# A change to a kernel

A Trainium2 kernel in raw Bass. Each change is traced through the code before it is run; then its result is given, and at the end why.

## The inputs

From the reference program:

~~~python
kernel_name = 'mk_gnn_ffn_d4_gnn_r8_38f386'
~~~

The reference program's inputs, by name, type and shape:

~~~text
x: float32 [6250, 256]
src: int32 [100000]
dst: int32 [100000]
edge_weight: float32 [100000]
L0_ffn_gate_w: float32 [256, 8]
L0_ffn_gate_b: float32 [8]
L0_ffn_w1: float32 [8, 256, 1024]
L0_ffn_b1: float32 [8, 1024]
L0_ffn_w2: float32 [8, 1024, 256]
L0_ffn_b2: float32 [8, 256]
L1_gnn_W: float32 [256, 256]
L1_gnn_a_left: float32 [8, 32]
L1_gnn_a_right: float32 [8, 32]
L1_ffn_weight: float32 [256, 256]
L1_ffn_bias: float32 [256]
L2_gnn_W: float32 [256, 256]
L2_gnn_b: float32 [256]
L2_gnn_bn_w: float32 [256]
L2_gnn_bn_b: float32 [256]
L2_ffn_gate_w: float32 [256, 8]
L2_ffn_gate_b: float32 [8]
L2_ffn_W1: float32 [8, 256, 512]
L2_ffn_b1: float32 [8, 512]
L2_ffn_W2: float32 [8, 512, 256]
L2_ffn_b2: float32 [8, 256]
L3_gnn_W_gcn: float32 [256, 64]
L3_gnn_b_gcn: float32 [64]
L3_gnn_g0: float32 [64]
L3_gnn_beta0: float32 [64]
L3_gnn_W1: float32 [64, 256]
L3_gnn_a_src1: float32 [4, 64]
L3_gnn_a_dst1: float32 [4, 64]
L3_gnn_b1: float32 [256]
L3_gnn_g1: float32 [256]
L3_gnn_beta1: float32 [256]
L3_gnn_W2: float32 [256, 256]
L3_gnn_a_src2: float32 [4, 64]
L3_gnn_a_dst2: float32 [4, 64]
L3_gnn_b2: float32 [256]
L3_gnn_g2: float32 [256]
L3_gnn_beta2: float32 [256]
L3_ffn_Wg: float32 [256, 8]
L3_ffn_bg: float32 [8]
L3_ffn_W1: float32 [8, 256, 512]
L3_ffn_b1: float32 [8, 512]
L3_ffn_W2: float32 [8, 512, 256]
L3_ffn_b2: float32 [8, 256]
~~~

## The kernel

This version passes the check below. Parts that the changes do not touch are left out, as marked.

~~~python
import numpy as np
import concourse.bass as bass
from concourse import mybir
from contextlib import ExitStack
F32 = mybir.dt.float32
BF16 = mybir.dt.bfloat16
I32 = mybir.dt.int32
ALU = mybir.AluOpType
ACT = mybir.ActivationFunctionType
AX = mybir.AxisListType
DVE, PE, ACTE, SPE = mybir.EngineType.DVE, mybir.EngineType.PE, mybir.EngineType.Activation, mybir.EngineType.SP
P = 128
N_NODES, D, N_EDGES = 6250, 256, 100000
NT = -(-N_NODES // P)
GROUP = 7
# ... lines 16 to 24 left out
BIG = 1e30
# ... lines 26 to 41 left out
    def sb(self, name, shape, dt=F32):
        return self.stack.enter_context(self.nc.sbuf_tensor(f"{self.name}_{name}", shape, dt))
    def ps(self, name, shape, dt=F32):
        return self.stack.enter_context(self.nc.psum_tensor(f"{self.name}_{name}", shape, dt))
    def sem(self, name):
        self.sems.append(self.nc.alloc_semaphore(f"{self.name}_{name}"))
        return self.sems[-1]
class Chain:
    def __init__(self, eng, sem, base=0):
        self.eng, self.sem, self.base, self.n = eng, sem, base, 0
    def do(self, ins, wait=True):
        ins.then_inc(self.sem, 1)
        self.n += 1
        if wait:
            self.eng.wait_ge(self.sem, self.base + self.n)
def by_two(eng, n, body):
    with eng.Fori(0, n // 2) as i:
        body(2 * i, 0)
        body(2 * i + 1, 1)
    if n % 2:
        body(n - 1, 0)
def dram_view(ap, offset, dims):
    return bass.AP(tensor=ap.tensor, offset=offset, ap=[list(d) for d in dims])
def registers(nc, engine, values, most, waited):
    if waited:
        _, loaded = nc.values_load_multi_w_load_instructions(values, engines=(engine,), min_val=0, max_val=most)
    else:
        _, loaded = nc.values_load_multi_w_load_instructions(values, engines=(engine,), min_val=0, max_val=most,
                                                             skip_runtime_bounds_check_because="the program has made them itself, in this range")
# ... lines 71 to 88 left out
            def _(dv):
                nc.vector.memset(g.x[:, NT - 1, :], 0.0).then_inc(pad, 1)
                dv.wait_ge(seq, 1)
                nc.vector.tensor_copy(g.iota[:, :], iota_i[:, :]).then_inc(placed, 1)
# ... lines 93 to 98 left out
        self.start, self.start_next, self.not_first, self.not_last, self.seen, self.seen_b, self.tmp = (
            ph.sb(n, [P, NC, J], BF16) for n in ("start", "start_next", "not_first", "not_last", "seen", "seen_b", "edge_tmp"))
# ... lines 101 to 103 left out
        self.more, self.more_to, self.more_from = ph.sb("more", [1, NC]), ph.sb("more_to", [1, NC]), ph.sb("more_from", [1, NC])
# ... lines 105 to 107 left out
        self.tri = ph.sb("tri", [NT, NT])
# ... lines 109 to 111 left out
        self.block, self.block_i, self.part_i, self.chunk_i = (
            ph.sb("block", [P, NT]), ph.sb("block_i", [P, NT], I32), ph.sb("part_i", [P, NT], I32), ph.sb("chunk_i", [P, NT], I32))
# ... lines 114 to 116 left out
        bank = ph.ps("p_edge", [P, 512])
# ... lines 118 to 164 left out
        V, n = self.nc.vector, self.BLOCKS
# ... lines 166 to 173 left out
        V, ch = self.nc.vector, Chain(dv, self.ops)
        self.ch = ch
# ... lines 176 to 185 left out
        V, ch, around = self.nc.vector, self.ch, self.around
# ... lines 187 to 199 left out
        V, ch = self.nc.vector, self.ch
# ... lines 201 to 214 left out
        V, ch = self.nc.vector, self.ch
# ... lines 216 to 224 left out
        ch.do(V.scalar_tensor_tensor(out=self.rest_of[:, :], in0=self.part_of[:, :], scalar=float(NC), in1=self.chunk_of[:, :], op0=ALU.mult, op1=ALU.add))
        V.tensor_copy(self.block_i[:, :], self.rest_of[:, :]).then_inc(self.listed, 1)
    def scans(self, dv):
        V, ch, g = self.nc.vector, self.ch, self.g
        flat = lambda t: t[:, :, :].rearrange("p c j -> p (c j)")
        seen, seen_b, tmp, not_first, not_last, start, start_next = (
            self.seen, self.seen_b, self.tmp, self.not_first, self.not_last, self.start, self.start_next)
# ... lines 232 to 237 left out
        ch.do(V.tensor_tensor_scan(flat(seen), flat(not_first), flat(start), 0.0, ALU.mult, ALU.max), wait=False)
# ... lines 239 to 245 left out
        V, ch, g = self.nc.vector, self.ch, self.g
        first_at, first_i, more, more_to, more_from = self.first_at, self.first_i, self.more, self.more_to, self.more_from
# ... lines 248 to 265 left out
        V = self.nc.vector
# ... lines 267 to 269 left out
        V, ch, g = self.nc.vector, self.ch, self.g
# ... lines 271 to 273 left out
        ch.do(V.tensor_reduce(out=self.rest_of[:, :], in_=self.found, axis=AX.X, op=ALU.add))
        ch.do(V.scalar_tensor_tensor(out=self.low[:, 0:NT], in0=self.block[:, :], scalar=float(J), in1=self.rest_of[:, :], op0=ALU.mult, op1=ALU.add))
# ... lines 276 to 283 left out
        ch.do(V.scalar_tensor_tensor(out=rest, in0=chunk, scalar=float(J), in1=rest, op0=ALU.mult, op1=ALU.add))
        ch.do(V.scalar_tensor_tensor(out=rest, in0=part, scalar=float((NC - 1) * J), in1=rest, op0=ALU.mult, op1=ALU.add))
# ... lines 286 to 288 left out
        ch.do(V.scalar_tensor_tensor(out=rest, in0=g.no_edges[:, :], scalar=2.0 * EP, in1=rest, op0=ALU.mult, op1=ALU.add))
        ch.do(V.tensor_copy(g.first_edge[:, :], rest))
    def count(self, pe, h):
        mm, n = self.nc.tensor.matmul, self.BLOCKS
# ... lines 293 to 299 left out
        mm = self.nc.tensor.matmul
# ... lines 301 to 305 left out
    def turn(self, pe):
        pe.wait_ge(self.hist_ready, 2)
        self.nc.tensor.transpose(self.p_below, self.below[:, :], self.g.ident[0:NT, 0:NT]).then_inc(self.below_done, 1)
# ... lines 309 to 313 left out
        mm, slide = self.nc.tensor.matmul, self.g.slide
# ... lines 315 to 321 left out
    sb = lambda n, s, d=F32: nc.keep.enter_context(nc.sbuf_tensor(n, s, d))
# ... lines 323 to 325 left out
    g.slide, g.ones, g.iota = sb("slide", [P, 3 * P]), sb("ones", [P, P]), sb("iota", [P, P])
    g.ident = g.slide[:, P:2 * P]
# ... lines 328 to 335 left out
    g.agg_wide = sb("agg", [P, NT + 1, D + 16])
# ... lines 337 to 342 left out
    g.filled = nc.alloc_semaphore("filled")
# ... lines 344 to 349 left out
        self.mean, self.var, self.std, self.gap, self.eps = (ph.sb(n, [P, NT]) for n in ("n_mean", "n_var", "n_std", "n_gap", "n_eps"))
        self.measured, self.ops, self.rooted = ph.sem("n_measured"), ph.sem("n_ops"), ph.sem("n_rooted")
    def tile(self, i):
        one = bass.ds(i, 1)
        flat = lambda t: t.rearrange("p a d -> p (a d)")
        self.nc.vector.bn_stats(flat(self.stats[:, one, :]), flat(self.g.x[:, one, :])).then_inc(self.measured, 1)
    def vector(self, dv):
        V, g = self.nc.vector, self.g
        stats, mean, var, std, gap = (t[:, :] if len(t.shape) == 2 else t for t in (self.stats, self.mean, self.var, self.std, self.gap))
        ch = Chain(dv, self.ops)
# ... lines 360 to 365 left out
        ch.do(V.scalar_tensor_tensor(out=gap, in0=gap, scalar=0.25, in1=gap, op0=ALU.mult, op1=ALU.mult))
        ch.do(V.scalar_tensor_tensor(out=var, in0=var, scalar=1.0 / D, in1=gap, op0=ALU.mult, op1=ALU.add))
        dv.wait_ge(self.rooted, 1)
        ch.do(V.reciprocal(g.rstd[:, :], std))
        ch.do(V.scalar_tensor_tensor(out=g.shift[:, :], in0=mean, scalar=-1.0, in1=g.rstd[:, :], op0=ALU.mult, op1=ALU.mult))
    def scalar(self, ac):
        ac.wait_ge(self.ops, 7)
        self.nc.scalar.activation(self.std[:, :], self.var[:, :], ACT.Sqrt, bias=self.eps[:, 0:1]).then_inc(self.rooted, 1)
class GroupNorms:
    def __init__(self, nc, g, ph, tag="g"):
        self.nc, self.g = nc, g
        self.stats = ph.sb(f"{tag}_stats", [P, NT, 6])
        self.mean, self.var, self.std, self.gap, self.eps = (ph.sb(f"{tag}_{n}", [P, NT]) for n in ("mean", "var", "std", "gap", "eps"))
        self.measured, self.varied, self.rooted, self.fitted = (ph.sem(f"{tag}_{n}") for n in ("measured", "varied", "rooted", "fitted"))
    def start(self, dv):
        self.first, self.second = Chain(dv, self.varied), Chain(dv, self.fitted)
        self.first.do(self.nc.vector.memset(self.eps[:, :], LN_EPS))
    def tile(self, i):
        self.nc.vector.bn_stats(self.stats[:, i, :], self.g.x[:, i, :]).then_inc(self.measured, 1)
    def spread(self, dv, n):
        V, of, do = self.nc.vector, slice(n * GROUP, (n + 1) * GROUP), self.first.do
        stats, mean, var, gap = self.stats[:, of, :], self.mean[:, of], self.var[:, of], self.gap[:, of]
# ... lines 388 to 391 left out
        do(V.tensor_scalar(mean, mean, 0.5, None, ALU.mult), wait=False)
        do(V.scalar_tensor_tensor(out=gap, in0=gap, scalar=0.25, in1=gap, op0=ALU.mult, op1=ALU.mult))
        do(V.scalar_tensor_tensor(out=var, in0=var, scalar=1.0 / D, in1=gap, op0=ALU.mult, op1=ALU.add))
    def root(self, ac, n):
        of = slice(n * GROUP, (n + 1) * GROUP)
        ac.wait_ge(self.varied, 1 + 6 * (n + 1))
        self.nc.scalar.activation(self.std[:, of], self.var[:, of], ACT.Sqrt, bias=self.eps[:, 0:1]).then_inc(self.rooted, 1)
    def fit(self, dv, n):
        V, g, of, do = self.nc.vector, self.g, slice(n * GROUP, (n + 1) * GROUP), self.second.do
        dv.wait_ge(self.rooted, n + 1)
        do(V.reciprocal(g.rstd[:, of], self.std[:, of]))
        do(V.scalar_tensor_tensor(out=g.shift[:, of], in0=self.mean[:, of], scalar=-1.0, in1=g.rstd[:, of], op0=ALU.mult, op1=ALU.mult))
    def wait_fit(self, eng, n):
        eng.wait_ge(self.fitted, 2 * (n + 1))
def normalised(nc, g, out, i):
    return nc.scalar.activation(out, g.x[:, bass.ds(i, 1), :].rearrange("p a d -> p (a d)"), ACT.Identity,
                                scale=g.rstd[:, bass.ds(i, 1)], bias=g.shift[:, bass.ds(i, 1)])
# ... lines 409 to 429 left out
        def normalise(i, s):
            ac.wait_ge(self.turned, i + 1)
            if self.from_x:
                normalised(nc, self.g, self.xn[:, s, :], i).then_inc(self.normal, 1)
            else:
                f = self.g.agg[:, bass.ds(i, 1), 0:self.kb * kp].rearrange("p a d -> p (a d)")
                nc.scalar.activation(self.xn[:, s, :], f, ACT.Identity).then_inc(self.normal, 1)
        def copy(i, s):
            ac.wait_ge(self.turned, i + 3)
            ac.wait_ge(self.multiplied, i + 1)
            nc.scalar.activation(self.xt[0:kp, s, :, :], self.p_x[s][0:kp, :, :], ACT.Identity).then_inc(self.copied, 1)
# ... lines 441 to 453 left out
        def multiply(i, s):
            pe.wait_ge(self.copied, i + 3)
            pe.wait_ge(self.taken, i + 1)
            for b in range(kb):
                last = nc.tensor.matmul(self.out[s][:, :], self.xt[0:kp, s, b, :], rhs[0:kp, b, :], start=(b == 0), stop=(b == kb - 1))
            last.then_inc(self.multiplied, 1)
# ... lines 460 to 485 left out
        def copy(i, s):
            ac.wait_ge(self.turned, i + 1)
            if i >= 2:
                ac.wait_ge(self.multiplied, i - 1)
            nc.scalar.activation(self.xt[:, s, :, :], self.p_x[s][:, :, :], ACT.Identity).then_inc(self.copied, 1)
            if behind is not None:
                behind(i)
# ... lines 493 to 495 left out
        def turn(i, s):
            pe.wait_ge(self.normal, i + 1)
            if i >= 2:
                pe.wait_ge(self.copied, i - 1)
            for b in range(2):
                last = nc.tensor.transpose(self.p_x[s][:, b, :], self.xn[:, s, b * P:(b + 1) * P], self.g.ident[:, :])
            last.then_inc(self.turned, 1)
        def multiply(i, s):
            pe.wait_ge(self.copied, i + 1)
            if i >= 2:
                pe.wait_ge(self.taken, i - 1)
            for b in range(2):
                last = nc.tensor.matmul(self.out[s][:, :], self.xt[:, s, b, :], rhs[:, b, :], start=(b == 0), stop=(b == 1))
            last.then_inc(self.multiplied, 1)
# ... lines 510 to 684 left out
                    def take(n, s):
                        room(n, s)
                        for u in range(GROUP):
                            take_tile(n, s, u)
                    in_groups(dv, take)
            @block.scalar
            def _(ac):
                prod.scalar(ac)
# ... lines 693 to 870 left out
                    def do(what, ins):
                        assert ATT[n.n] == what
                        n.do(ins)
# ... lines 874 to 920 left out
                def add(c, tile):
                    dv.wait_ge(shifted, c + 1)
                    for k in range(2):
                        into = g.agg_wide[:, bass.ds(tile + k, 1), 0:W].rearrange("p a w -> p (a w)")
                        V.tensor_tensor(into, into, p_out[k][:, 0:W], ALU.add).then_inc(added, 1)
                    dv.wait_ge(added, 2 * c + 4)
# ... lines 927 to 1122 left out
def linear_layer(nc, g, name, table, heads, eps, w, bias, rows):
    H, C, NG = heads, D // heads, NT // GROUP
    with Phase(nc, name) as ph:
# ... lines 1126 to 1138 left out
        with nc.Block() as block:
# ... lines 1140 to 1176 left out
            def _(dv):
# ... lines 1178 to 1196 left out
                def add(n):
                    x = g.x[:, of(n), :]
                    dv.wait_ge(own_added, n + 1)
                    V.tensor_tensor(x, x, g.agg[:, of(n), 0:D], ALU.add).then_inc(added, 1)
                    dv.wait_ge(added, n + 1)
# ... lines 1202 to 1221 left out
                for n in range(-1, NG + 1):
                    for u in range(GROUP):
                        if n + 1 < NG:
# ... lines 1225 to 1230 left out
                            if u >= 3:
                                for k in ((0, 1), (2, 3), (4, 5), (6,))[u - 3]:
                                    first.tile((n + 1) * GROUP + k)
# ... lines 1234 to 1244 left out
            def _(ac):
                def rows_of(i):
                    if i % GROUP == 0:
                        second.wait_fit(ac, i // GROUP)
                    normalised(nc, g, g.agg[:, i, 0:D], i).then_inc(made, 1)
# ... lines 1250 to 1260 left out
            def _(pe):
                pe.wait_ge(w_loaded, 16)
                for ob in range(2):
                    for ib in range(2):
                        nc.tensor.transpose(p_w[:, 2 * ob + ib, :], w_in[:, ob, ib * P:(ib + 1) * P], g.ident[:, :]).then_inc(turned, 1)
                pe.wait_ge(placed, 4)
# ... lines 1267 to 1313 stand in the diff
class TableWeights:
    def __init__(self, nc, g, ph, w, a_left, a_right, heads, KB, kp):
        self.nc, self.g, self.w, self.sides, self.H, self.KB, self.kp = nc, g, w, (a_left, a_right), heads, KB, kp
        H = heads
# ... lines 1318 to 1322 left out
        bank = ph.ps("p_wa", [P, 512])
# ... lines 1324 to 1334 left out
    def tensor(self, pe):
        nc, kp = self.nc, self.kp
        pe.wait_ge(self.w_loaded, 5 * 16)
        for ib in range(self.KB):
# ... lines 1339 to 1342 left out
            last.then_inc(self.wt, 1)
# ... lines 1344 to 1372 left out
def turned_norm(nc, g, name, kind, bias, gamma, beta, elu=False, heads=0, own_table=None, w=None, table_of=None, table=None, inject=None):
    BN_EPS, NB = 1e-5, 3
# ... lines 1375 to 1378 left out
    C = D // H if H else 0
# ... lines 1380 to 1692 left out
def gcn_table(nc, g, name, w, weights):
    F, NG = 64, NT // GROUP
# ... lines 1695 to 1716 left out
            def _(ac):
                nc.scalar.activation(std[:, :], g.deg[:, :], ACT.Sqrt, bias=g.ones[:, 0:1]).then_inc(rooted, 1)
                prod.scalar(ac)
            @block.tensor
            def _(pe):
                pe.wait_ge(loaded, 16)
                prod.tensor(pe, wsb)
            @block.vector
            def _(dv):
                dv.wait_ge(rooted, 1)
                nc.vector.reciprocal(g.dinv[:, :], std[:, :]).then_inc(ops, 1)
                dv.wait_ge(ops, 1)
                def take(i):
                    dv.wait_ge(prod.multiplied, i + 1)
                    nc.vector.tensor_scalar(g.agg[:, i, F:2 * F], prod.out[i % 2][:, :], g.dinv[:, i:i + 1], None, ALU.mult).then_inc(prod.taken, 1)
                feed.vector(dv, take)
# ... lines 1733 to 1749 left out
CAP = 977
ROOM = 1024
TILES = (2 * N_NODES + E * (P - 1)) // P
AHEAD = 4
OUT = 1000000.0
RW = D + 4
REGION = NP
ROWS = (E - 1) * REGION + TILES * P
BACK = 2 * NP
assert CAP == -(-5 * N_NODES // (4 * E)) and TILES % 2 == 1 and TILES * P > REGION
def pipeline(eng, n, stages, unroll=2, peeled=0, before=None):
# ... lines 1761 to 1771 left out
    with eng.Fori(0, turns) as r:
        if before:
            before(unroll * r + a, unroll)
        for u in range(unroll):
            for lead, f in stages:
# ... lines 1777 to 1797 stand in the diff
        em_i, em, region = ph.sb("em_i", [P, GROUP, E], I32), group("em"), group("region")
        mask = ph.sb("mask", [P, E, GROUP + 1])
        ids_i, ids = ph.sb("ids_i", [P, NT], I32), ph.sb("ids", [P, NT])
        valid, invalid = ph.sb("valid", [P, GROUP]), ph.sb("invalid", [P, GROUP])
# ... lines 1802 to 1832 stand in the diff
                G.iota(ids_i[:, :], [[P, NT]], base=0, channel_multiplier=1).then_inc(seq, 1)
                G.iota(em_i[:, :, :], [[0, GROUP], [1, E]], base=-E, channel_multiplier=0).then_inc(seq, 1)
                G.iota(who_i[:, :], [[1, 1]], base=0, channel_multiplier=1).then_inc(seq, 1)
                G.iota(at_i[:, :], [[1, TILES]], base=0, channel_multiplier=0).then_inc(seq, 1)
                G.memset(tri[:, :], 0.0).then_inc(tri_ready, 1)
# ... lines 1838 to 1905 stand in the diff
                    pe.wait_ge(copied, t + 1)
# ... lines 1907 to 1932 stand in the diff
                V = nc.vector
                ch = Chain(dv, ops)
                dv.wait_ge(seq, 4)
                ch.do(V.tensor_copy(ids[:, :], ids_i[:, :]))
                ch.do(V.tensor_copy(em[:, :, :], em_i[:, :, :]))
                ch.do(V.tensor_copy(who[:, :], who_i[:, :]))
                ch.do(V.tensor_scalar(region[:, :, :], em[:, :, :], float(E), float(REGION), ALU.add, ALU.mult))
                ch.do(V.memset(mask[:, :, :], 1.0))
                ch.do(V.memset(mask[:, :, 0:1], 0.0))
                ch.do(V.memset(cnt[:, 0, :, 0:1], 0.0))
# ... lines 1943 to 2002 stand in the diff
                RT = ROOM // P
                ch.do(V.tensor_scalar(count[:, :], count[:, :], float(CAP), None, ALU.min))
                ch.do(V.tensor_scalar(te[:, 0:RT], at[:, 0:RT], float(P), who[:, 0:1], ALU.mult, ALU.add))
                pen = g.pen[:, 0:E * RT].rearrange("p (e t) -> p e t", e=E)
                ch.do(V.tensor_tensor(pen, te[:, 0:RT].unsqueeze(1).to_broadcast([P, E, RT]), count[:, :].unsqueeze(2).to_broadcast([P, E, RT]), ALU.is_ge))
                ch.do(V.tensor_scalar(g.pen[:, 0:E * RT], g.pen[:, 0:E * RT], OUT, None, ALU.mult))
def front_by_tile(nc, g, name, w, bias, softmax, prefetch):
    K, NG, NR, NV = 2, NT // GROUP, 8, 2
    with Phase(nc, name) as ph:
        wsb, gb = ph.sb("wsb", [P, 2, E]), ph.sb("gb", [P, E])
        xt = ph.sb("xt", [P, 2, 2, P])
        p_x = [ph.ps(f"p_x{s}", [P, 2, P]) for s in range(2)]
        p_log = [ph.ps(f"p_log{s}", [P, GROUP, E]) for s in range(2)]
        p_pos = [ph.ps(f"p_pos{s}", [P, E, GROUP]) for s in range(2)]
        p_tot, p_inv = ph.ps("p_tot", [P, E]), ph.ps("p_inv", [P, 2, TILES])
        score = ph.sb("score", [P, NT, E])
        best, best2, total, gap = (ph.sb(n, [P, NT]) for n in ("best", "best2", "total", "gap"))
        group = lambda n: ph.sb(n, [P, GROUP, E])
        first, second, later, eq, em = (group(n) for n in ("first", "second", "later", "eq", "em"))
        cnt, pre = ph.sb("cnt", [P, 2, E, GROUP + 1]), ph.sb("pre", [P, 2, E, GROUP + 1])
        em_i, mask = ph.sb("em_i", [P, GROUP, E], I32), ph.sb("mask", [P, E, GROUP + 1])
        valid, who_i, who = ph.sb("valid", [P, GROUP]), ph.sb("who_i", [P, 1], I32), ph.sb("who", [P, 1])
# ... lines 2025 to 2027 left out
        row = ph.sb("row", [P, NR, D])
# ... lines 2029 to 2031 left out
        spare = g.agg_wide[:, :, :].rearrange("p t w -> p (t w)")
        end = (NT + 1) * (D + 16)
        at, ind, te, rem, low = (spare[:, end - (k + 1) * TILES:end - k * TILES] for k in range(5))
        count, tiles, bases, more = (ph.sb(n, [P, E]) for n in ("count", "tiles", "bases", "more"))
        count_i = ph.sb("count_i", [P, E], I32)
        tri = ph.sb("tri", [P, P])
        loaded, seq, tri_ready, ops = (ph.sem(n) for n in ("loaded", "seq", "tri_ready", "ops"))
        normal, turned, copied, multiplied, taken, chosen, counted, ranked = (
            ph.sem(n) for n in ("normal", "turned", "copied", "multiplied", "taken", "chosen", "counted", "ranked"))
# ... lines 2041 to 2078 left out
                def normalise(t):
                    if t >= NR:
                        ac.wait_ge(kept[t % NR], 16 * (t // NR))
                        ac.wait_ge(turned, t - NR + 1)
                    normalised(nc, g, row[:, t % NR, :], t).then_inc(normal, 1)
                def copy(t):
                    ac.wait_ge(turned, t + 1)
                    if t >= 2:
                        ac.wait_ge(multiplied, t - 1)
                    nc.scalar.activation(xt[:, t % 2, :, :], p_x[t % 2][:, :, :], ACT.Identity).then_inc(copied, 1)
# ... lines 2089 to 2256 left out
class RoomWeights:
    def __init__(self, nc, own, w1, b1, w2, b2):
# ... lines 2259 to 2264 left out
        self.w_in = [nc.alloc_semaphore(f"e0_w_in{s}") for s in range(2)]
# ... lines 2266 to 2276 left out
class TileWeights:
    def __init__(self, nc, g, own, w1, b1, w2, b2):
# ... lines 2279 to 2283 left out
        F = self.F
# ... lines 2285 to 2441 left out
                def copy(e, s, t):
                    ac.wait_ge(turned, RT * e + t + 1)
                    if not starting(e):
                        ac.wait_ge(up, NU * e - NU + 2)
                    ac.nop(nofuse=True)
                    nc.scalar.activation(xt[s][:, :, t * P:(t + 1) * P], p_x[t % 2][:, :, :], ACT.Identity).then_inc(copied, 1)
# ... lines 2448 to 2521 left out
def experts_by_tile(nc, g, name, wt):
    F, HB = wt.F, wt.HB
# ... lines 2524 to 2549 left out
            def _(sp):
                sp.dma_start(b2s[:, :, :].rearrange("p e f -> p (e f)"), wt.b2.rearrange("(o e) f -> o (e f)", o=1).to_broadcast([P, E * D])).then_inc(b2_in, 16)
# ... lines 2552 to 2576 left out
                def turn(i, s, at):
                    pe.wait_ge(x_in[s], uses(i, s))
                    pe.wait_ge(copied, i + 1)
                    for k in range(2):
                        last = nc.tensor.transpose(p_x[s % 2][:, k, :], xin[:, s, k * P:(k + 1) * P], g.ident[:, :])
                    last.then_inc(turned, 1)
# ... lines 2583 to 2622 left out
                def copy(i, s, at):
                    dv.wait_ge(turned, i + 3)
                    dv.wait_ge(up, i + 1)
                    nc.vector.tensor_copy(xt[:, s % 2, :, :], p_x[s % 2][:, :, :]).then_inc(copied, 1)
# ... lines 2627 to 2632 left out
def combine(nc, g, name, weights, measured=False, out=None):
    K, NG, NB = len(weights), NT // GROUP, 3
    with Phase(nc, name) as ph:
# ... lines 2636 to 2641 left out
        with nc.Block() as block:
# ... lines 2643 to 2662 left out
            def _(dv):
                V = nc.vector
                done = 0
                for n in range(NG):
                    dv.wait_ge(got[n % NB], 16 * K * (n // NB + 1))
                    for k in range(K):
                        if plain:
# ... lines 2670 to 2672 left out
                            V.tensor_tensor(x, x, row[:, n % NB, k, :, :], ALU.add).then_inc(used, 1)
                            done += 1
                        else:
                            for u in range(GROUP):
# ... lines 2677 to 2680 left out
                                V.scalar_tensor_tensor(out=x, in0=row[:, n % NB, k, u, :], scalar=weights[k][:, i:i + 1], in1=x, op0=ALU.mult, op1=ALU.add).then_inc(used, 1)
                                done += 1
                    if measured:
                        dv.wait_ge(used, done)
                        for u in range(GROUP):
                            norms.tile(n * GROUP + u)
# ... lines 2687 to 2689 left out
def setup4(nc, g):
    sb = lambda n, s, d=F32: nc.keep.enter_context(nc.sbuf_tensor(n, s, d))
    dr = lambda n, s, d=F32: nc.dram_tensor(n, s, d, kind="Internal").ap()
    g.weight1, g.weight2 = sb("weight1", [P, NT]), sb("weight2", [P, NT])
    g.pen, g.token, g.goes = sb("pen", [P, TILES]), sb("token", [P, TILES], I32), sb("goes", [P, TILES], I32)
    g.tile_expert = sb("tile_expert", [1, AHEAD + TILES + AHEAD], I32)
    g.expert_rows, g.back, g.rows = dr("expert_rows", [ROWS, RW]), dr("back", [BACK, D]), dr("rows", [NP, D])
# ... lines 2697 to 2703 stand in the diff
def top2_ffn(nc, g, gw, gb, w1, b1, w2, b2, softmax, out=None):
    with ExitStack() as own:
        wt = TileWeights(nc, g, own, w1, b1, w2, b2)
        front_by_tile(nc, g, "r2", gw, gb, softmax, wt.load)
        experts_by_tile(nc, g, "e2", wt)
    if out is not None:
        combine(nc, g, "c2", [None, None], False, out)
TP = EP // P
# ... lines 2712 to 2722 left out
LG = 7
# ... lines 2724 to 2732 left out
def rotations(nc, g):
    with Phase(nc, "rot") as ph:
        spare = g.agg_wide[:, :, :].rearrange("p t w -> p (t w)")
# ... lines 2736 to 2806 left out
        with nc.Block() as block:
# ... lines 2808 to 3193 left out
            def _(pe):
# ... lines 3195 to 3213 left out
                with pe.Fori(0, n) as b:
# ... lines 3215 to 3221 left out
                    for k in range(LEVELS):
                        pe.wait_ge(powered, LEVELS * b + k + 1)
                        now = powers[k % 2]
                        if k < LEVELS - 1:
                            mm(p_l[(k + 1) % 2][:, 0:P], now[:, 1, :], now[:, 0, :], start=True, stop=True)
                            mm(p_l[(k + 1) % 2][:, P:2 * P], now[:, 0, :], now[:, 1, :], start=True, stop=True).then_inc(squared, 1)
                        pe.wait_ge(so, at + (T_MADE if k == 0 else LEVEL + k))
                        mm(p_t[:, 0:D], now[:, 1, :], t[:, :], start=True, stop=True).then_inc(applied, 1)
# ... lines 3230 to 3238 left out
                    for h in range(2):
                        mm(p_m[h][:, 0:D + 1], writes[:, h * P:(h + 1) * P], x[:, :], start=True, stop=True).then_inc(spread, 1)
# ... lines 3241 to 3245 left out
                mm(p_x[:, 0:D], top_row[:, :], m[:, 1, :], start=True, stop=True).then_inc(topped, 1)
                pe.wait_ge(fo, 12)
                for c in range(2):
                    for h in range(2):
                        last_one = nc.tensor.transpose(p_t[:, (2 * c + h) * P:(2 * c + h + 1) * P], m[:, h, c * P:(c + 1) * P], g.ident[:, :])
                last_one.then_inc(m_turned, 1)
def l0_gnn(nc, g):
    with ExitStack() as own:
# ... lines 3254 to 3263 stand in the diff
    setup4(nc, g)
    constants(nc, g)
    l0_gnn(nc, g)
    l0_ffn(nc, g, a)
# ... lines 3268 to 3288 left out
~~~

## The check

Each version is built for the chip and then run in the instruction-level simulator with its race detector on. The run must end, and the outputs must be finite and agree with the reference within bounds. A version can fail by a data race, a semaphore race, a deadlock, NaN or inf, wrong values, a read of memory that it has not written, or a refusal by the build. The simulator fills memory that was never written with NaN and refuses most reads of bytes that still belong to an earlier tile. The race detector takes semaphore waits and drains, with what follows from them, as order. Queue order serves between TensorE's matmuls and transposes, except in the row-tile case below; on another engine it does not order a compute instruction's write after an earlier compute instruction's read, whatever the distance. It also counts as data races, when nothing orders them, two engines on one PSUM bank and 32-partition quadrant, reads included; two matmuls from different row tiles of one tiling mode into one bank and quadrant; and two Pool instructions in which different Q7 cores both read or both write the same 16 partitions, the cores being counted from each operand's start partition. A wait on an engine's compute instruction covers its earlier compute instructions. Most reads of SBUF or PSUM bytes last written under another tensor's name are refused, padding included.

## Change 1, to the kernel above

~~~diff
--- before.py
+++ after.py
@@ -1267,47 +1267,6 @@
                 prod.tensor(pe, wt)
 def tile_of(t, i, n):
     return t[:, bass.ds(i, 1), 0:n].rearrange("p a d -> p (a d)")
-def x_plus_product(nc, g, name, rhs, bias=None):
-    with Phase(nc, name) as ph:
-        prod = Products(nc, g, ph, 2, P, D, True)
-        norms = Norms(nc, g, ph)
-        wide = ph.sb("wide", [P, D])
-        loaded, biased = ph.sem("loaded"), ph.sem("biased")
-        with nc.Block() as block:
-            @block.sync
-            def _(sp):
-                if bias is not None:
-                    sp.dma_start(wide[:, :], bias.rearrange("(o n) -> o n", o=1).to_broadcast([P, D])).then_inc(loaded, 16)
-            @block.scalar
-            def _(ac):
-                prod.scalar(ac)
-                norms.scalar(ac)
-            @block.tensor
-            def _(pe):
-                prod.tensor(pe, rhs)
-            @block.gpsimd
-            def _(gp):
-                if bias is not None:
-                    gp.wait_ge(loaded, 16)
-                    def add(i, s):
-                        x = tile_of(g.x, i, D)
-                        gp.wait_ge(prod.normal, i + 3)
-                        gp.nop(nofuse=True)
-                        nc.gpsimd.tensor_tensor(x, x, wide[:, :], ALU.add).then_inc(biased, 1)
-                    by_two(gp, NT, add)
-            @block.vector
-            def _(dv):
-                nc.vector.sem_inc(prod.taken, 2)
-                def take(i, s):
-                    x = tile_of(g.x, i, D)
-                    dv.wait_ge(prod.multiplied, i + 3)
-                    if bias is not None:
-                        dv.wait_ge(biased, i + 1)
-                    nc.vector.tensor_tensor(x, x, prod.out[s][:, :], ALU.add).then_inc(prod.taken, 1)
-                    dv.wait_ge(prod.taken, i + 3)
-                    norms.tile(i)
-                by_two(dv, NT, take)
-                norms.vector(dv)
 QT = 4
 NQ = -(-NT // QT)
 QW = QT * P
@@ -1777,21 +1736,25 @@
                 f(unroll * r + (a + u + lead), (a + u + lead) % unroll, u + lead)
     for t in range(a + unroll * turns, n - min(leads)):
         step(t)
-def front(nc, g, name, w, bias, top2, softmax, prefetch, room_known=None):
-    K, NG = 1 + top2, NT // GROUP
-    NB = 5 if top2 else NG
+def product_front(nc, g, name, rhs, w, bias, prefetch, room_known):
+    NG, LAG = NT // GROUP, 12
     with Phase(nc, name) as ph:
+        xn, xt = ph.sb("xn", [P, 2, D]), ph.sb("xt", [P, 2, 2, P])
         wsb, gb = ph.sb("wsb", [P, 2, E]), ph.sb("gb", [P, E])
-        xt = ph.sb("xt", [P, 2, 2, P])
+        rt = ph.sb("rt", [P, 2, 2, P])
         p_x = [ph.ps(f"p_x{s}", [P, 2, P]) for s in range(2)]
-        p_log = [ph.ps(f"p_log{s}", [P, GROUP, E]) for s in range(2)]
-        p_pos = [ph.ps(f"p_pos{s}", [P, E, GROUP]) for s in range(2)]
-        p_tot = ph.ps("p_tot", [P, E])
+        p_r = [ph.ps(f"p_r{s}", [P, 2, P]) for s in range(2)]
+        out = [ph.ps(f"out{s}", [P, D]) for s in range(2)]
+        bank = ph.ps("p_log", [P, 4 * GROUP * E + E])
+        p_log = [bank[:, s * GROUP * E:(s + 1) * GROUP * E].rearrange("p (t e) -> p t e", e=E) for s in range(2)]
+        p_pos = [bank[:, (2 + s) * GROUP * E:(3 + s) * GROUP * E].rearrange("p (e t) -> p e t", e=E) for s in range(2)]
+        p_tot = bank[:, 4 * GROUP * E:4 * GROUP * E + E]
         score = ph.sb("score", [P, NT, E])
-        best, best2, total, gap = (ph.sb(n, [P, NT]) for n in ("best", "best2", "total", "gap"))
-        put = ph.sb("put", [P, K, NT], I32)
+        best, total = ph.sb("best", [P, NT]), ph.sb("total", [P, NT])
+        put = ph.sb("put", [P, NT], I32)
         group = lambda n: ph.sb(n, [P, GROUP, E])
-        first, second, later, eq, tmp, place, over = (group(n) for n in ("first", "second", "later", "eq", "tmp", "place", "over"))
+        eq, place, over = (group(n) for n in ("eq", "place", "over"))
+        first, tmp = ph.sb("first", [P, 2, GROUP, E]), ph.sb("tmp", [P, 2, GROUP, E])
         pick, slot = ph.sb("pick", [P, GROUP]), ph.sb("slot", [P, GROUP])
         cnt = ph.sb("cnt", [P, 2, E, GROUP + 1])
         pre = ph.sb("pre", [P, 2, E, GROUP + 1])
@@ -1802,31 +1765,34 @@
         who_i, who = ph.sb("who_i", [P, 1], I32), ph.sb("who", [P, 1])
         spare = g.agg_wide[:, :, :].rearrange("p t w -> p (t w)")
         end = (NT + 1) * (D + 16)
-        assert NT * RW + 5 * TILES <= end
-        row = ph.sb("row", [P, NB, GROUP, RW]) if top2 else spare[:, 0:NT * RW].rearrange("p (n u w) -> p n u w", n=NG, u=GROUP)
-        at, ind, te, tr, rem = (spare[:, end - (k + 1) * TILES:end - k * TILES] for k in range(5))
+        assert NT * RW + 2 * D + 2 * TILES <= end
+        row = spare[:, 0:NT * RW].rearrange("p (n u w) -> p n u w", n=NG, u=GROUP)
+        at, te = (spare[:, end - (k + 1) * TILES:end - k * TILES] for k in range(2))
         at_i = ph.sb("at_i", [P, TILES], I32)
-        count, tiles, bases, grow, more = (ph.sb(n, [P, E]) for n in ("count", "tiles", "bases", "grow", "more"))
-        count_i = ph.sb("count_i", [P, E], I32)
+        count = ph.sb("count", [P, E])
         tri = ph.sb("tri", [P, P])
+        norms = GroupNorms(nc, g, ph)
         loaded, seq, tri_ready, ops = (ph.sem(n) for n in ("loaded", "seq", "tri_ready", "ops"))
+        fed, fed_turned, fed_copied, summed, added = (ph.sem(n) for n in ("fed", "fed_turned", "fed_copied", "summed", "added"))
         normal, named, turned, copied, multiplied, taken = (
             ph.sem(n) for n in ("normal", "named", "turned", "copied", "multiplied", "taken"))
         chosen, counted, put_ready, weighed, exped, less = (ph.sem(n) for n in ("chosen", "counted", "put_ready", "weighed", "exped", "less"))
-        scattered = [ph.sem(f"scattered{s}") for s in range(NB)]
+        scattered = ph.sem("scattered")
         by_tile = lambda t: t.rearrange("p e t -> p t e")
         flat = lambda t: t.rearrange("p e t -> p (e t)")
         over_e = lambda t: t.unsqueeze(2).to_broadcast([P, GROUP, E])
         tiles_of = lambda n: slice(n * GROUP, (n + 1) * GROUP)
-        weigh_early = softmax and not top2
-        assert top2 or weigh_early
         put_w = D + 2
+        STEPS = NT + LAG
+        ending = lambda t, after: (t - after) % GROUP == GROUP - 1 and 0 <= t - after < NT
+        group_of = lambda t, after: (t - after) // GROUP
+        CHOOSE, COUNT, PLACE = LAG + 1, LAG + 3, LAG + 4
         with nc.Block() as block:
             @block.sync
             def _(sp):
                 sp.dma_start(wsb[:, :, :], w.rearrange("(b p) n -> p b n", p=P)).then_inc(loaded, 16)
                 sp.dma_start(gb[:, :], bias.rearrange("(o n) -> o n", o=1).to_broadcast([P, E])).then_inc(loaded, 16)
-                prefetch(sp, lambda n: sp.wait_ge(put_ready, K * n))
+                prefetch(sp, lambda n: sp.wait_ge(put_ready, n))
             @block.gpsimd
             def _(gp):
                 G = nc.gpsimd
@@ -1838,68 +1804,81 @@
                 gp.wait_ge(tri_ready, 1)
                 G.affine_select(out=tri[:, :], in_=tri[:, :], compare_op=ALU.is_ge, fill=1.0,
                                 base=0, pattern=[[-1, P]], channel_multiplier=1).then_inc(tri_ready, 1)
-                if room_known:
-                    room_known(gp)
+                room_known(gp)
                 for n in range(NG):
                     gp.wait_ge(named, n + 1)
                     gp.wait_ge(normal, GROUP * (n + 1))
-                    if weigh_early:
-                        gp.wait_ge(weighed, n + 1)
-                    for k in range(K):
-                        gp.wait_ge(put_ready, K * n + k + 1)
-                        for u in range(GROUP):
-                            t = n * GROUP + u
-                            gp.indirect_dma_start(g.expert_rows, bass.IndirectOffsetOnAxis(put[:, k, t:t + 1], 0), row[:, n % NB, u, 0:put_w], None,
-                                                  bounds_check=ROWS - 1, oob_is_err=False).then_inc(scattered[n % NB], 16)
-                for s in range(NB):
-                    gp.wait_ge(scattered[s], 16 * K * GROUP * len(range(s, NG, NB)))
+                    gp.wait_ge(weighed, n + 1)
+                    gp.wait_ge(put_ready, n + 1)
+                    for u in range(GROUP):
+                        t = n * GROUP + u
+                        gp.indirect_dma_start(g.expert_rows, bass.IndirectOffsetOnAxis(put[:, t:t + 1], 0), row[:, n, u, 0:put_w], None,
+                                              bounds_check=ROWS - 1, oob_is_err=False).then_inc(scattered, 16)
+                gp.wait_ge(scattered, 16 * NT)
             @block.scalar
             def _(ac):
+                def feed(t):
+                    if t >= 2:
+                        ac.wait_ge(fed_turned, t - 1)
+                    normalised(nc, g, xn[:, t % 2, :], t).then_inc(fed, 1)
+                def copy_fed(t):
+                    ac.wait_ge(fed_turned, t + 1)
+                    if t >= 2:
+                        ac.wait_ge(summed, t - 1)
+                    nc.scalar.activation(xt[:, t % 2, :, :], p_x[t % 2][:, :, :], ACT.Identity).then_inc(fed_copied, 1)
                 def normalise(t):
                     n, u = divmod(t, GROUP)
-                    if u == 0 and n >= NB:
-                        ac.wait_ge(scattered[n % NB], 16 * K * GROUP * (n // NB))
-                    normalised(nc, g, row[:, n % NB, u, 0:D], t).then_inc(normal, 1)
+                    if u == 0:
+                        norms.wait_fit(ac, n)
+                    normalised(nc, g, row[:, n, u, 0:D], t).then_inc(normal, 1)
                 def name_rows(n):
                     if n == 0:
                         ac.wait_ge(ops, 1)
-                    nc.scalar.activation(row[:, n % NB, :, D:D + 1].rearrange("p t a -> p (t a)"), ids[:, tiles_of(n)], ACT.Identity).then_inc(named, 1)
-                def copy(t):
-                    ac.wait_ge(turned, t + 1)
-                    if t >= 2:
-                        ac.wait_ge(multiplied, t - 1)
-                    nc.scalar.activation(xt[:, t % 2, :, :], p_x[t % 2][:, :, :], ACT.Identity).then_inc(copied, 1)
+                    nc.scalar.activation(row[:, n, :, D:D + 1].rearrange("p t a -> p (t a)"), ids[:, tiles_of(n)], ACT.Identity).then_inc(named, 1)
                 def exps(n):
                     ac.wait_ge(less, n + 1)
-                    nc.scalar.activation(tmp[:, :, :], tmp[:, :, :], ACT.Exp).then_inc(exped, 1)
-                if room_known:
-                    room_known(ac)
-                normalise(0)
-                for t in range(NT):
+                    nc.scalar.activation(tmp[:, n % 2, :, :], tmp[:, n % 2, :, :], ACT.Exp).then_inc(exped, 1)
+                room_known(ac)
+                feed(0)
+                feed(1)
+                copy_fed(0)
+                for t in range(STEPS + 6):
+                    if t + 2 < NT:
+                        feed(t + 2)
+                    if 0 <= t - LAG + 2 < NT:
+                        normalise(t - LAG + 2)
+                        if (t - LAG + 2) % GROUP == 0:
+                            name_rows((t - LAG + 2) // GROUP)
                     if t + 1 < NT:
-                        normalise(t + 1)
-                    copy(t)
-                    n, u = divmod(t, GROUP)
-                    if u == 0:
-                        name_rows(n)
-                    if weigh_early and u == 1 and n >= 1:
-                        exps(n - 1)
-                if weigh_early:
-                    exps(NG - 1)
-                if softmax and top2:
-                    ac.wait_ge(less, 1)
-                    nc.scalar.activation(score[:, :, :], score[:, :, :], ACT.Exp).then_inc(exped, 1)
-                    nc.scalar.activation(gap[:, :], gap[:, :], ACT.Exp).then_inc(exped, 1)
+                        copy_fed(t + 1)
+                    if ending(t, CHOOSE + 1):
+                        exps(group_of(t, CHOOSE + 1))
+                    if ending(t, 1):
+                        norms.root(ac, group_of(t, 1))
             @block.tensor
             def _(pe):
                 mm = nc.tensor.matmul
+                def turn_fed(t):
+                    pe.wait_ge(fed, t + 1)
+                    if t >= 2:
+                        pe.wait_ge(fed_copied, t - 1)
+                    for k in range(2):
+                        last = nc.tensor.transpose(p_x[t % 2][:, k, :], xn[:, t % 2, k * P:(k + 1) * P], g.ident[:, :])
+                    last.then_inc(fed_turned, 1)
+                def product(t):
+                    pe.wait_ge(fed_copied, t + 1)
+                    if t >= 2:
+                        pe.wait_ge(added, t - 1)
+                    for k in range(2):
+                        last = mm(out[t % 2][:, :], xt[:, t % 2, k, :], rhs[:, k, :], start=(k == 0), stop=(k == 1))
+                    last.then_inc(summed, 1)
                 def turn(t):
                     n, u = divmod(t, GROUP)
                     pe.wait_ge(normal, t + 1)
                     if t >= 2:
                         pe.wait_ge(copied, t - 1)
                     for k in range(2):
-                        last = nc.tensor.transpose(p_x[t % 2][:, k, :], row[:, n % NB, u, k * P:(k + 1) * P], g.ident[:, :])
+                        last = nc.tensor.transpose(p_r[t % 2][:, k, :], row[:, n, u, k * P:(k + 1) * P], g.ident[:, :])
                     last.then_inc(turned, 1)
                 def multiply(t):
                     n, u = divmod(t, GROUP)
@@ -1907,26 +1886,29 @@
                     if u == 0 and n >= 2:
                         pe.wait_ge(taken, n - 1)
                     for k in range(2):
-                        last = mm(p_log[n % 2][:, u, :], xt[:, t % 2, k, :], wsb[:, k, :], start=(k == 0), stop=(k == 1))
+                        last = mm(p_log[n % 2][:, u, :], rt[:, t % 2, k, :], wsb[:, k, :], start=(k == 0), stop=(k == 1))
                     last.then_inc(multiplied, 1)
                 def positions(n):
                     s = n % 2
                     pe.wait_ge(chosen, n + 1)
                     if n >= 2:
-                        pe.wait_ge(put_ready, K * (n - 1))
+                        pe.wait_ge(put_ready, n - 1)
                     mm(p_pos[s][:, :, :], tri[:, :], cnt[:, s, :, 1:GROUP + 1], start=True, stop=False)
                     mm(p_pos[s][:, :, :], g.ones[:, :], pre[:, s, :, 0:GROUP], start=False, stop=True).then_inc(counted, 1)
+                turn_fed(0)
                 pe.wait_ge(loaded, 32)
                 pe.wait_ge(tri_ready, 2)
-                turn(0)
-                for t in range(NT):
+                for t in range(STEPS + 6):
                     if t + 1 < NT:
-                        turn(t + 1)
-                    multiply(t)
-                    n, u = divmod(t, GROUP)
-                    if u == 3 and n >= 1:
-                        positions(n - 1)
-                positions(NG - 1)
+                        turn_fed(t + 1)
+                    if t < NT:
+                        product(t)
+                    if 0 <= t - LAG + 1 < NT:
+                        turn(t - LAG + 1)
+                    if 0 <= t - LAG < NT:
+                        multiply(t - LAG)
+                    if ending(t, COUNT):
+                        positions(group_of(t, COUNT))
                 mm(p_tot[:, :], g.ones[:, :], pre[:, (NG - 1) % 2, :, GROUP], start=True, stop=True).then_inc(counted, 1)
             @block.vector
             def _(dv):
@@ -1943,60 +1925,70 @@
                 ch.do(V.memset(valid[:, :], 1.0))
                 ch.do(V.tensor_scalar(valid[:, GROUP - 1:GROUP], who[:, :], float(LAST), None, ALU.is_lt))
                 ch.do(V.tensor_scalar(invalid[:, :], valid[:, :], -OUT, OUT, ALU.mult, ALU.add))
+                norms.start(dv)
                 dv.wait_ge(loaded, 32)
-                def pick_first(out, scores, peak, last):
-                    ch.do(V.tensor_reduce(out=peak, in_=scores, axis=AX.X, op=ALU.max))
-                    ch.do(V.tensor_tensor(eq[:, :, :], scores, over_e(peak), ALU.is_equal))
-                    ch.do(V.tensor_tensor(eq[:, :, :], eq[:, :, :], em[:, :, :], ALU.mult))
-                    ch.do(V.tensor_reduce(out=pick[:, :], in_=eq[:, :, :], axis=AX.X, op=ALU.min))
-                    ch.do(V.tensor_tensor(out, em[:, :, :], over_e(pick[:, :]), ALU.is_equal))
-                    if last:
-                        ch.do(V.tensor_tensor(out, out, over_e(valid[:, :]), ALU.mult))
-                for n in range(NG):
+                def take(t):
+                    x = g.x[:, t, :]
+                    dv.wait_ge(summed, t + 1)
+                    V.tensor_tensor(x, x, out[t % 2][:, :], ALU.add).then_inc(added, 1)
+                    dv.wait_ge(added, t + 1)
+                    norms.tile(t)
+                def copy(t):
+                    dv.wait_ge(turned, t + 1)
+                    if t >= 2:
+                        dv.wait_ge(multiplied, t - 1)
+                    V.tensor_copy(rt[:, t % 2, :, :], p_r[t % 2][:, :, :]).then_inc(copied, 1)
+                def choose(n):
                     s, last, gs = n % 2, n == NG - 1, tiles_of(n)
-                    sc = score[:, gs, :]
-                    both = by_tile(cnt[:, s, :, 1:GROUP + 1])
+                    sc, one = score[:, gs, :], first[:, s, :, :]
                     dv.wait_ge(multiplied, GROUP * (n + 1))
                     V.tensor_tensor(sc, p_log[s][:, :, :], gb[:, :].unsqueeze(1).to_broadcast([P, GROUP, E]), ALU.add).then_inc(taken, 1)
                     dv.wait_ge(taken, n + 1)
-                    pick_first(first[:, :, :], sc, best[:, gs], last)
-                    if top2:
-                        if n >= NB:
-                            dv.wait_ge(scattered[n % NB], 16 * K * GROUP * (n // NB))
-                        ch.do(V.tensor_copy(row[:, n % NB, :, D + 1:D + 2].rearrange("p t a -> p (t a)"), pick[:, :]))
-                        ch.do(V.scalar_tensor_tensor(out=later[:, :, :], in0=first[:, :, :], scalar=-BIG, in1=sc, op0=ALU.mult, op1=ALU.add))
-                        pick_first(second[:, :, :], later[:, :, :], best2[:, gs], last)
-                        ch.do(V.tensor_tensor(both, first[:, :, :], second[:, :, :], ALU.add))
-                    else:
-                        ch.do(V.tensor_copy(both, first[:, :, :]))
+                    ch.do(V.tensor_reduce(out=best[:, gs], in_=sc, axis=AX.X, op=ALU.max))
+                    ch.do(V.tensor_tensor(eq[:, :, :], sc, over_e(best[:, gs]), ALU.is_equal))
+                    ch.do(V.tensor_tensor(eq[:, :, :], eq[:, :, :], em[:, :, :], ALU.mult))
+                    ch.do(V.tensor_reduce(out=pick[:, :], in_=eq[:, :, :], axis=AX.X, op=ALU.min))
+                    ch.do(V.tensor_tensor(one, em[:, :, :], over_e(pick[:, :]), ALU.is_equal))
+                    if last:
+                        ch.do(V.tensor_tensor(one, one, over_e(valid[:, :]), ALU.mult))
+                    ch.do(V.tensor_copy(by_tile(cnt[:, s, :, 1:GROUP + 1]), one))
                     V.tensor_tensor_scan(flat(pre[:, s, :, :]), flat(mask[:, :, :]), flat(cnt[:, s, :, :]), 0.0, ALU.mult, ALU.add).then_inc(chosen, 1)
                     dv.wait_ge(chosen, n + 1)
+                    if n >= 1:
+                        dv.wait_ge(counted, n)
                     ch.do(V.tensor_copy(cnt[:, 1 - s, :, 0:1], pre[:, s, :, GROUP:GROUP + 1]))
-                    if weigh_early:
-                        if n >= 1:
-                            dv.wait_ge(weighed, n)
-                        V.tensor_tensor(tmp[:, :, :], sc, over_e(best[:, gs]), ALU.subtract).then_inc(less, 1)
+                    if n >= 2:
+                        dv.wait_ge(weighed, n - 1)
+                    V.tensor_tensor(tmp[:, s, :, :], sc, over_e(best[:, gs]), ALU.subtract).then_inc(less, 1)
+                def put_group(n):
+                    s, last, gs = n % 2, n == NG - 1, tiles_of(n)
                     dv.wait_ge(counted, n + 1)
                     where = by_tile(p_pos[s][:, :, :])
-                    if not top2:
-                        ch.do(V.tensor_scalar(over[:, :, :], where, CAP - 0.5, OUT, ALU.is_ge, ALU.mult))
+                    ch.do(V.tensor_scalar(over[:, :, :], where, CAP - 0.5, OUT, ALU.is_ge, ALU.mult))
                     ch.do(V.tensor_tensor(place[:, :, :], where, region[:, :, :], ALU.add))
-                    if not top2:
-                        ch.do(V.tensor_tensor(place[:, :, :], place[:, :, :], over[:, :, :], ALU.add))
-                    for k, chosen_one in enumerate((first, second)[:K]):
-                        ch.do(V.tensor_tensor(eq[:, :, :], chosen_one[:, :, :], place[:, :, :], ALU.mult))
-                        ch.do(V.tensor_reduce(out=slot[:, :], in_=eq[:, :, :], axis=AX.X, op=ALU.add))
-                        if last:
-                            ch.do(V.tensor_tensor(slot[:, :], slot[:, :], invalid[:, :], ALU.add))
-                        V.tensor_copy(put[:, k, gs], slot[:, :]).then_inc(put_ready, 1)
-                        dv.wait_ge(put_ready, K * n + k + 1)
-                    if weigh_early:
-                        dv.wait_ge(exped, n + 1)
-                        ch.do(V.tensor_reduce(out=total[:, gs], in_=tmp[:, :, :], axis=AX.X, op=ALU.add))
-                        V.reciprocal(row[:, n % NB, :, D + 1:D + 2].rearrange("p t a -> p (t a)"), total[:, gs]).then_inc(weighed, 1)
-                if softmax and top2:
-                    ch.do(V.tensor_tensor(gap[:, :], best2[:, :], best[:, :], ALU.subtract))
-                    V.tensor_tensor(score[:, :, :], score[:, :, :], best[:, :].unsqueeze(2).to_broadcast([P, NT, E]), ALU.subtract).then_inc(less, 1)
+                    ch.do(V.tensor_tensor(place[:, :, :], place[:, :, :], over[:, :, :], ALU.add))
+                    ch.do(V.tensor_tensor(eq[:, :, :], first[:, s, :, :], place[:, :, :], ALU.mult))
+                    ch.do(V.tensor_reduce(out=slot[:, :], in_=eq[:, :, :], axis=AX.X, op=ALU.add))
+                    if last:
+                        ch.do(V.tensor_tensor(slot[:, :], slot[:, :], invalid[:, :], ALU.add))
+                    V.tensor_copy(put[:, gs], slot[:, :]).then_inc(put_ready, 1)
+                    dv.wait_ge(put_ready, n + 1)
+                    dv.wait_ge(exped, n + 1)
+                    ch.do(V.tensor_reduce(out=total[:, gs], in_=tmp[:, s, :, :], axis=AX.X, op=ALU.add))
+                    V.reciprocal(row[:, n, :, D + 1:D + 2].rearrange("p t a -> p (t a)"), total[:, gs]).then_inc(weighed, 1)
+                for t in range(STEPS + 6):
+                    if 0 <= t - LAG < NT:
+                        copy(t - LAG)
+                    if t < NT:
+                        take(t)
+                    if ending(t, 0):
+                        norms.spread(dv, group_of(t, 0))
+                    if ending(t, 2):
+                        norms.fit(dv, group_of(t, 2))
+                    if ending(t, CHOOSE):
+                        choose(group_of(t, CHOOSE))
+                    if ending(t, PLACE):
+                        put_group(group_of(t, PLACE))
                 dv.wait_ge(counted, NG + 1)
                 ch.do(V.tensor_copy(count[:, :], p_tot[:, :]))
                 ch.do(V.tensor_copy(at, at_i[:, :]))
@@ -2697,7 +2689,7 @@
 def l0_ffn(nc, g, a):
     with ExitStack() as own:
         wt = RoomWeights(nc, own, *(a["L0_ffn_" + n] for n in ("w1", "b1", "w2", "b2")))
-        front(nc, g, "r0", a["L0_ffn_gate_w"], a["L0_ffn_gate_b"], False, True, wt.first_two, lambda gp: gp.wait_ge(g.filled, 16 * g.fills))
+        product_front(nc, g, "r0", g.mt, a["L0_ffn_gate_w"], a["L0_ffn_gate_b"], wt.first_two, lambda eng: eng.wait_ge(g.filled, 16 * g.fills))
         nc.clear_and_free_semaphores([g.filled])
         nc.all_engine_barrier()
         experts_by_room(nc, g, "e0", wt)
@@ -3254,10 +3246,9 @@
         sb = lambda n, s, d=F32: own.enter_context(nc.sbuf_tensor(n, s, d))
         dr = lambda n, s, d=F32: nc.dram_tensor(n, s, d, kind="Internal").ap()
         g.w_dram = g.a["edge_weight"]
-        g.mt = sb("mt", [P, 2, D])
+        g.mt = g.agg_wide[:, :, :].rearrange("p t w -> p (t w)")[:, NT * RW:NT * RW + 2 * D].rearrange("p (k d) -> p k d", k=2)
         g.late_records, g.steps = dr("late_records", [P * (TP + 2), 4]), dr("steps", [EP + UB, 2 * VAR])
         rotations(nc, g)
-        x_plus_product(nc, g, "l0g", g.mt[:, :, 0:D])
 def gnn_ffn_stack(nc, a, out):
     g = setup(nc, a, out)
     setup3(nc, g)
~~~

### Trace

1. Hunks in order.
- Hunk 1: `x_plus_product` is removed, with its phase end, `Norms`, and waits on `prod.multiplied`, `prod.taken`.
- Hunk 2: `front` becomes `product_front`, `LAG = 12`. New SBUF `xn`, `rt`; `first`, `tmp` doubled. New PSUM `p_r[2]`, `out[2]`; `p_log[0..1]`, `p_pos[0..1]`, `p_tot` become column slices of one tensor `bank`.
- Hunk 3: `row` is `spare[:, 0:NT*RW]`; `GroupNorms`; semaphores `fed`, `fed_turned`, `fed_copied`, `summed`, `added`, one `scattered`; `CHOOSE, COUNT, PLACE` = 13, 15, 16.
- Hunk 4: GpSimd scatter for one choice; ScalarE `feed`, `copy_fed`, `normalise`, `exps`, `root`; TensorE `turn_fed`, `product`, `turn` into `p_r`.
- Hunk 5: `multiply` reads `rt`; the merged TensorE loop.
- Hunk 6: VectorE `take`, `copy`, `choose`, `put_group`, merged loop.
- Hunk 7: the call passes `g.mt`.
- Hunk 8: `g.mt` moves into `agg_wide` at column `NT*RW`.

2. Constants. NT = 49, NG = 7. E is defined in lines left out; the assert CAP = 977 = ceil(31250/(4E)) gives E = 8. TILES = (12500 + 8·127)//128 = 105. The loops run t = 0..66. `ending(t, a)` for group n fires at t = 7n + 6 + a: spread 7n+6, root 7n+7, fit 7n+8, choose 7n+19, exps 7n+20, positions 7n+21, put_group 7n+22 (last: 64, inside the loop).

3. Space. PSUM tensors: `p_x` 2, `p_r` 2, `out` 2 (1 KiB each), `bank` 4·56+8 = 232 fp32 = 928 bytes. Seven tensors, at most seven of eight banks. Within `bank`: `p_log[0]` columns 0-55, `p_log[1]` 56-111, `p_pos[0]` 112-167, `p_pos[1]` 168-223, `p_tot` 224-231, all on 128 partitions. These lie in one 2 KiB bank, as a 928-byte tensor; the allocator's placement lines are not printed. In `agg_wide`: `row` ends at 12740, `g.mt` takes 12740..13251, `te` starts at 13600 − 210 = 13390. The assert holds: 13462 ≤ 13600. Whether `rotations` uses those columns of its own `spare` lies in lines left out.

4. Does `g.x` tile t get overwritten by `take(t)` before `feed(t)` has read it? `take` waits `summed >= t+1`; `product(t)` waited `fed_copied >= t+1`; `copy_fed(t)` waited `fed_turned >= t+1`; `turn_fed(t)` waited `fed >= t+1`. The chain closes it. Slot reuse: `xn` by `fed_turned >= t-1`, `p_x` by `fed_copied >= t-1`, `xt` by `summed >= t-1`, `out` by `added >= t-1`.

5. `g.rstd`, `g.shift` are now read by `feed` (old values) and rewritten by `fit(n)`. `fit(n)` waits `rooted >= n+1`, incremented by `root(n)` at ScalarE step 7n+7, after `feed(7n+6)` at step 7n+4; a wait on an engine's compute instruction covers its earlier compute instructions. `feed(7n+7..)` reads other columns. `normalise(7n)` at step 7n+10 waits `fitted >= 2(n+1)`, so it sees the new values.

6. Deadlock? `root(0)` (ScalarE step 7) needs `spread(0)` (VectorE 6), which needs `product(6)`, needing `copy_fed(6)` (ScalarE 5). `normalise(0)` (ScalarE 10) needs `fit(0)` (VectorE 8). `turn(0)` (TensorE 11) needs it; `copy(0)` (VectorE 12) needs `turn(0)`; `multiply(0)` (TensorE 12) needs `copy(0)`; `product(12)` before it needs `added >= 11`, VectorE step 10. `choose(0)` (VectorE 19) needs `multiply(6)` (TensorE 18). `positions(0)` (21) needs `choose(0)`; `exps(0)` is ScalarE 20; `put_group(0)` is VectorE 22. `multiply(14)` (26) needs `taken >= 1`, from step 19. Every wait points to an earlier or same-step, earlier-placed instruction; no cycle among the printed lines. The count `1 + 6(n+1)` on `varied` depends on lines 388 to 391, left out.

7. The shared bank. Does any wait keep TensorE's writes and VectorE's reads of `bank` apart? The Trainium skill, page "PSUM — Partial Sum Buffer", states that two engines on one bank and quadrant collide even on disjoint columns, and that guarding must go by bank, not address.
VectorE step 19: `copy(7)` increments `copied` to 8; `take(19)`; then `choose(0)` waits `multiplied >= 7` and reads `p_log[0]` in `V.tensor_tensor(sc, p_log[s][:, :, :], ...).then_inc(taken, 1)`.
TensorE step 19: `turn_fed(20)`, `product(19)`, `turn(8)`, `multiply(7)`. `multiply(7)` has n = 1, u = 0, and writes `p_log[1][:, 0, :]`, columns 56-63 of the same bank. Its waits: `copied >= 8`; `taken` is waited only `if u == 0 and n >= 2`.

8. Is the write ordered after the read? TensorE's waits up to there on VectorE are `added >= 18` (`take(17)`), `copied >= 7`, `copied >= 8`. All three increments precede `choose(0)` in VectorE's stream, so none covers the read. Its waits on ScalarE lead back to `fitted >= 4` from `fit(1)` at VectorE step 15, also earlier.
Is the read ordered after the write? VectorE waited `turned >= 8` (`turn(7)`, step 18), `multiplied >= 6`, `summed >= 20` and `multiplied >= 7`. `summed >= 20` comes from `product(19)`, which precedes `multiply(7)` in TensorE's program. Nothing covers `multiply(7)`. The matmul pair and the VectorE read are unordered on one bank and all four quadrants: a data race by the check's rule, fixed by the program text. In the old code `p_log[0]` and `p_log[1]` were separate tensors, and the waits were sized for that.

9. It recurs. `put_group(0)` at VectorE step 22 reads `p_pos[0]` after `copy(10)` has raised `copied` to 11; `multiply(10)` at TensorE step 22 waits only `copied >= 11` and writes `p_log[1][:, 3, :]`. A middle group: `choose(3)` at step 40 against `multiply(28)`, which waits `taken >= 3`, met by `choose(2)` alone. For the last group, `choose(6)` at step 61 has no `multiply` left to meet.

10. Accumulation bits in `bank`. Each group is an adjacent start/stop pair in TensorE's order, so no other `start=True` falls inside an open group; a later start clears bits, not data. Values are not spoiled by this.

11. Remaining places. `cnt[:, 1-s, :, 0:1]` is written after `counted >= n`; `positions` reads columns 1 onward and `pre`. `pre[:, s]` rewritten in `choose(n)` was read by `positions(n-2)`, covered by `counted >= n-1` in `put_group(n-2)`. `tmp[:, s]` reuse waits `weighed >= n-1`; `first[:, s]` reuse follows the chained waits in `put_group(n-2)`. `rt` reuse waits `multiplied >= t-1`, `p_r` reuse `copied >= t-1`. `scattered` is waited only at its full 16·49 = 784. New operands are fp32, each VectorE instruction takes one PSUM input, and GpSimd touches no PSUM.

12. Weighing. No space refusal or deadlock follows from the printed lines. The placement of `g.mt` inside `rotations` cannot be settled from them. The first fault shown is step 8: `multiply(7)` writing `bank` while `choose(0)` reads it, unordered on every schedule, repeated in step 9. The forecast is a data race, a PSUM bank conflict.

Verdict before the run: it fails with a data race (chance of passing: 4 in 100).

### Result

The version failed with a data race.

~~~text
PsumBankConflict: PSUM bank conflict (core 0): DVE READ(r0_1744_p_log) and the earlier PE WRITE(r0_1744_p_log) both use PSUM bank 6, partitions 0-31, and nothing orders them: the earlier instruction is PE instruction #356 and engine DVE is only synchronized with PE instructions through #352.
Prior Instruction I-2504 :  PE Matmult out=[dt.float32@r0_1744_p_log_set+56:[[232, 128], [1, 8]]] in=[dt.float32@r0_1744_wsb_set+8:[[16, 128], [1, 8]], dt.float32@r0_1744_rt_set+384:[[512, 128], [1, 128]]] start_tensor_calc=False stop_tensor_calc=True tile_size=(128, 128) tile_position=(0, 0)  update:S[r0_1744_multiplied]++1
Current Instruction I-3207 : DVE TensorTensor wait:S[r0_1744_multiplied]>=7 out=[dt.float32@r0_1744_score_set:[[392, 128], [1, 56]]] in=[dt.float32@r0_1744_p_log_set:[[232, 128], [1, 56]], dt.float32@r0_1744_gb_set:[[8, 128], [0, 7], [1, 8]]] op=AluOpType.add  update:S[r0_1744_taken]++1
~~~

## Trying a fix

Steps 7 and 8 found this fault: PE #356 (I-2504, column 56) is `multiply(7)`, the DVE read I-3207 is `choose(0)`, synchronized through #352, in bank 6. Step 9's `p_pos` read needs the same cure: one bank per parity, held by TensorE's waits until `put_group` has read.

~~~diff
--- before.py
+++ after.py
@@ -1746,8 +1746,8 @@
         p_r = [ph.ps(f"p_r{s}", [P, 2, P]) for s in range(2)]
         out = [ph.ps(f"out{s}", [P, D]) for s in range(2)]
-        bank = ph.ps("p_log", [P, 4 * GROUP * E + E])
-        p_log = [bank[:, s * GROUP * E:(s + 1) * GROUP * E].rearrange("p (t e) -> p t e", e=E) for s in range(2)]
-        p_pos = [bank[:, (2 + s) * GROUP * E:(3 + s) * GROUP * E].rearrange("p (e t) -> p e t", e=E) for s in range(2)]
-        p_tot = bank[:, 4 * GROUP * E:4 * GROUP * E + E]
+        banks = [ph.ps(f"p_log{s}", [P, 2 * GROUP * E + E]) for s in range(2)]
+        p_log = [banks[s][:, 0:GROUP * E].rearrange("p (t e) -> p t e", e=E) for s in range(2)]
+        p_pos = [banks[s][:, GROUP * E:2 * GROUP * E].rearrange("p (e t) -> p e t", e=E) for s in range(2)]
+        p_tot = banks[1][:, 2 * GROUP * E:2 * GROUP * E + E]
         score = ph.sb("score", [P, NT, E])
         best, total = ph.sb("best", [P, NT]), ph.sb("total", [P, NT])
@@ -1885,5 +1885,5 @@
                     pe.wait_ge(copied, t + 1)
                     if u == 0 and n >= 2:
-                        pe.wait_ge(taken, n - 1)
+                        pe.wait_ge(put_ready, n - 1)
                     for k in range(2):
                         last = mm(p_log[n % 2][:, u, :], rt[:, t % 2, k, :], wsb[:, k, :], start=(k == 0), stop=(k == 1))
~~~

Group n+1's matmuls now use the other bank. Before group n+2 returns, `put_ready >= n + 1` covers both reads of group n; for n = 0, `put_group(0)` at step 22 precedes `multiply(14)` at step 26, so no cycle arises. `p_tot` uses bank parity 1, whose last `p_pos` read precedes `chosen >= 7`. Eight banks are needed, likely all available. The main remaining risk is a fault hidden in left-out lines, such as `rotations` beside the moved `g.mt`. Chance of passing: 87 in 100.

The patched version passed the check.

The pass confirms the split by parity, and that eight PSUM tensors fit, which the forecast rested on left-out lines. It cures the fault. The changed wait adds no order: `multiply(14)` already waits `copied >= 15`, and `copy(14)` at VectorE step 26 follows `put_group(0)` at step 22. No run tested either hunk alone. It gives up the packing into one bank, not an overlap; the patched version was not run on a chip.

## Why change 1 failed

The check's rule decides the case, and the Trainium skill, page "PSUM — Partial Sum Buffer", agrees: two engines on one bank and quadrant collide even on disjoint columns, with an error status and mostly wrong data for the reader. A chip would be harmed whenever the two overlap (not run). Before the change the separate `p_log{s}` and `p_pos{s}` tensors protected these accesses.

The trace in hindsight. Steps 7 and 8 decided it, and they hold.

Step 3 left bank placement to unprinted allocator lines; the message settles that `bank` lies in bank 6. Step 3's doubt on `g.mt` inside `rotations` and step 6's on the `varied` count rested on left-out lines. The patched version leaves both alone and passes, so neither makes the check fail. Step 9's further pairs do not appear in the message; the patched version puts the two sides of each pair in different banks.

To carry over. When a change packs PSUM buffers that were separate tensors into column slices of one bank, recheck every engine's access to any slice, read or write, against every other engine's access to any slice in the same 32-partition quadrant. Waits sized per buffer do not by themselves order accesses per bank.
